# A change to a kernel

A Trainium2 kernel in raw Bass. Each change is traced through the code before it is run; then its result is given, and at the end why.

## The inputs

From the reference program:

~~~python
kernel_name = 'mk_gps_d2_gnn_r8_24d7ae'
~~~

The reference program's inputs, by name, type and shape:

~~~text
x: float32 [1250, 768]
src: int32 [40000]
dst: int32 [40000]
edge_weight: float32 [40000]
L0_gnn_W1: float32 [768, 768]
L0_gnn_a_src1: float32 [8, 96]
L0_gnn_a_dst1: float32 [8, 96]
L0_gnn_b1: float32 [768]
L0_gnn_W2: float32 [768, 768]
L0_gnn_a_src2: float32 [1, 768]
L0_gnn_a_dst2: float32 [1, 768]
L0_gnn_b2: float32 [768]
L0_mix_W_qkv: float32 [2304, 768]
L0_mix_W_proj: float32 [768, 768]
L0_mix_b_proj: float32 [768]
L0_ffn_Wg: float32 [768, 8]
L0_ffn_W1: float32 [8, 768, 384]
L0_ffn_b1: float32 [8, 384]
L0_ffn_W2: float32 [8, 384, 768]
L0_ffn_b2: float32 [8, 768]
L1_gnn_Wd: float32 [768, 24]
L1_gnn_bd: float32 [24]
L1_gnn_Wu: float32 [24, 768]
L1_gnn_bu: float32 [768]
L1_gnn_W1: float32 [768, 256]
L1_gnn_b1: float32 [256]
L1_gnn_W2: float32 [256, 768]
L1_gnn_b2: float32 [768]
L1_mix_w_qkv: float32 [768, 2304]
L1_mix_w_proj: float32 [768, 768]
L1_mix_ln_in_g: float32 [768]
L1_mix_ln_in_b: float32 [768]
L1_mix_ln_out_g: float32 [768]
L1_mix_ln_out_b: float32 [768]
L1_ffn_w1: float32 [256, 768, 16]
L1_ffn_w2: float32 [768, 256, 16]
~~~

## The kernel

This version passes the check below. Parts that the changes do not touch are left out, as marked.

~~~python
from contextlib import ExitStack
import concourse.bass as bass
from concourse import mybir
ALU = mybir.AluOpType
ACT = mybir.ActivationFunctionType
AXX = mybir.AxisListType.X
F32 = mybir.dt.float32
I32 = mybir.dt.int32
BF16 = mybir.dt.bfloat16
FP16 = mybir.dt.float16
STAGE = 99
NODES, D, EDGES = 1250, 768, 40000
P = 128
TILE = 125
NT = NODES // TILE
KT = D // P
HALF = D // 2
HEADS, HC = 8, D // 8
FH, FD = 12, 64
EXP, DF = 8, 384
HID = 256
RANK = 24
NCP = 16
LN_EPS = 1e-5
SPAN = 0.2
SPLINE_H = 8.0 / 13.0
# ... lines 27 to 40 stand in the diff
FRING = 6
ORDER = (0, 3, 1, 2)
TAU = 256
NTAU = (2 * NODES + EXP * (TAU - 1)) // TAU
FULL = -(-NODES // TAU)
def make_plan():
# ... lines 47 to 58 left out
    def token_major(name, w0, w1):
        a, b = piece(*w0), piece(*w1)
        for i in range(NT):
            packet(name, i)
        used(a, b)
# ... lines 64 to 160 left out
def build(nc: bass.Bass, A, out):
    packets, pieces, last = make_plan()
    with ExitStack() as ctx:
        def sem(name):
            return ctx.enter_context(nc.semaphore(name))
        R_ACC, R_XT, R_CT, R_AA, R_H, R_WS = 7680, 7500, 7680, 12800, 7760, 7680
        arena = ctx.enter_context(nc.sbuf_tensor("arena", [P, R_ACC + R_XT + R_CT + R_AA + R_H + R_WS], F32))
        small = ctx.enter_context(nc.sbuf_tensor("small", [P, 2080], F32))
        ps = ctx.enter_context(nc.psum_tensor("ps", [P, 4, 1024], F32))
# ... lines 170 to 172 left out
        xt_r = region(R_ACC, R_XT)
        ct_r = region(R_ACC + R_XT, R_CT)
        aa_r = region(R_ACC + R_XT + R_CT, R_AA)
        h_r = region(R_ACC + R_XT + R_CT + R_AA, R_H)
        ws_r = region(R_ACC + R_XT + R_CT + R_AA + R_H, R_WS)
        acc = acc_r.rearrange("p (t d) -> p t d", t=NT)[0:TILE]
        xT = xt_r[:, 0:KT * NODES].rearrange("p (k n) -> p k n", k=KT)
        H = h_r[0:TILE, 0:NT * D].rearrange("p (t d) -> p t d", t=NT)
        at = [0]
# ... lines 182 to 185 left out
        ident = cut(128)
# ... lines 187 to 203 left out
        flagf = cut(4)
        flagi = cut(2).bitcast(I32)
# ... lines 206 to 211 left out
        onesc = cut(1)
        eo = [0]
        def ecut(n):
            eo[0] += n
            assert eo[0] <= R_XT
            return xt_r[:, eo[0] - n:eo[0]]
        iota_src = ecut(625).bitcast(FP16)
        src_c = ecut(ECOLS)
# ... lines 220 to 242 stand in the diff
        negA = aa_r[0:TILE, 0:6250].bitcast(BF16).rearrange("p (t n) -> p t n", t=NT)
        negX = xt_r[0:TILE, 0:6250].bitcast(BF16).rearrange("p (t n) -> p t n", t=NT)
        dummy = aa_r[0:TILE, 6300:6300 + 625].bitcast(BF16)
        arow = aa_r[0:TILE, 7000:7000 + 2 * D].rearrange("p (w d) -> p w d", w=2)
        prod = aa_r[0:TILE, 8560:8560 + 2 * D].rearrange("p (w d) -> p w d", w=2)
        srow = aa_r[0:TILE, 10200:10200 + 2500].rearrange("p (b n) -> p b n", b=2)
        drow = xt_r[0:TILE, 0:5000].rearrange("p (b w n) -> p b w n", b=2, w=2)
        e2 = xt_r[0:TILE, 5000:7500].rearrange("p (b n) -> p b n", b=2)
        O = ws_r[0:TILE, 0:NT * D].rearrange("p (t d) -> p t d", t=NT)
# ... lines 252 to 265 left out
        before = rcut(P)
# ... lines 267 to 330 left out
        def ev(name):
            if name not in events:
                events[name] = sem("ev_" + name)
            return events[name]
# ... lines 335 to 344 left out
        class Tally:
            def __init__(self, engine, semaphore):
                self.engine, self.semaphore, self.n = engine, semaphore, 0
            def step(self, ins):
                ins.then_inc(self.semaphore, 1)
                self.n += 1
                return ins
            def settle(self):
                self.engine.wait_ge(self.semaphore, self.n)
        def take(engine, *key):
            g = packets[key]
            engine.wait_ge(packet_ready, g + 1)
            return g
        def give(ins, g):
            ins.then_inc(slot_free[g % 4], 1)
        def gone(engine, *key):
            g = packets[key]
            for q in range(max(0, g - 3), g + 1):
                engine.wait_ge(slot_free[q % 4], q // 4 + 1)
        def emptied(engine, *key):
            g = packets[key]
            engine.wait_ge(slot_free[g % 4], g // 4 + 1)
        block = ctx.enter_context(nc.Block())
        @block.sync
        def _(sp):
            def load(dst, src, name):
                sp.dma_start(dst, src, allow_slow_non_contiguous=(name == "cols")).then_inc(ev(name), 16)
            sp.wait_ge(ev("raw_filled"), 1)
            for a, t in enumerate((A["src"], A["dst"], A["edge_weight"])):
                t = t.bitcast(F32) if a < 2 else t
                full = t[0:2 * P * P].rearrange("(r p e) -> p r e", r=2, p=P)
# ... lines 376 to 382 stand in the diff
            for w, n in enumerate(("in_g", "in_b", "out_g", "out_b")):
                load(gb_c[:, w, :], A["L1_mix_ln_" + n].rearrange("(k p) -> p k", p=P), "cols")
            load(rowb[0:TILE], A["L0_mix_b_proj"].partition_broadcast(TILE), "rowb")
            def square(t, lo):
                return t[:, lo:lo + HALF].rearrange("(k p) n -> p k n", p=P)
            WT = {"mWk": (A["mixT"], D), "mWv": (A["mixT"], 2 * D), "mWq": (A["mixT"], 0), "mWp": (A["projT"], 0),
                  "gW1": (A["L0_gnn_W1"], 0), "gW2": (A["L0_gnn_W2"], 0),
                  "vWq": (A["L1_mix_w_qkv"], 0), "vWk": (A["L1_mix_w_qkv"], D), "vWv": (A["L1_mix_w_qkv"], 2 * D),
                  "vWp": (A["L1_mix_w_proj"], 0)}
            order = sorted(pieces, key=pieces.get)
            def send(key):
                n = pieces[key]
                if n >= 3:
                    sp.wait_ge(packet_ready, last[order[n - 3]] + 1)
                name = key[0]
                if name in WT:
                    t, lo = WT[name]
                    dst, src = wslot[n % 3].rearrange("p (k n) -> p k n", k=KT), square(t, lo + HALF * key[1])
                elif name == "cW1":
                    dst = wslot[n % 3][:, 0:KT * HID].rearrange("p (k n) -> p k n", k=KT)
                    src = A["L1_gnn_W1"].rearrange("(k p) n -> p k n", p=P)
                elif name == "cW2":
                    dst = wslot[n % 3][:, 0:2 * D].rearrange("p (k n) -> p k n", k=2)
                    src = A["L1_gnn_W2"].rearrange("(k p) n -> p k n", p=P)
                sp.dma_start(dst, src).then_inc(piece_in[n % 3], 16)
# ... lines 408 to 417 stand in the diff
            sp.wait_ge(ev("mo_done"), 1)
            load(arow[:, 0, :], A["L0_gnn_a_src1"].rearrange("h c -> (h c)").partition_broadcast(TILE), "arow")
            load(arow[:, 1, :], A["L0_gnn_a_dst1"].rearrange("h c -> (h c)").partition_broadcast(TILE), "arow")
            for key in order[8:10]:
                send(key)
# ... lines 423 to 436 stand in the diff
            sp.wait_ge(packet_ready, packets["agg2", NT - 1] + 1)
            def expert(t):
                e = sp.value_load(eidi[0:1, t:t + 1], min_val=0, max_val=EXP - 1)
                if t >= 2:
                    sp.wait_ge(packet_ready, packets["sh", t - 2, 2] + 1)
                sp.dma_start(w1s[t % 2], A["L0_ffn_W1"][bass.ds(e, 1)].rearrange("e (k p) n -> p (e k) n", p=P))\
# ... lines 443 to 479 left out
            for key in order:
                if key[0] == "kW1":
                    n = pieces[key]
                    if n >= 3:
# ... lines 484 to 486 left out
                        else:
                            sp.wait_ge(packet_ready, last[order[n - 3]] + 1)
# ... lines 489 to 493 left out
                    if key == ("kW1", 0, 0):
                        sp.wait_ge(packet_ready, packets["T", "x4", NT - 1] + 1)
# ... lines 496 to 510 left out
            for i in range(NT):
                sp.wait_ge(ev("final"), i + 1)
                sp.dma_start(outv[:, i, :], acc[:, i, :]).then_inc(ev("out"), 16)
            sp.wait_ge(ev("out"), 16 * NT)
        @block.gpsimd
        def _(pool):
            own = Tally(pool, pool_step)
            own.step(pool.memset(raw[:, 0:2, :, :].bitcast(I32), -1))
            own.step(pool.memset(raw[:, 2, :, :], 0.0))
            own.step(pool.memset(ident, 0.0))
            own.settle()
            pool.memset(onesc, 1.0).then_inc(ev("raw_filled"), 1)
            own.step(pool.affine_select(out=ident, in_=ident, compare_op=ALU.not_equal, fill=1.0, base=0,
                                        pattern=[[-1, P]], channel_multiplier=1))
            own.settle()
# ... lines 526 to 534 stand in the diff
            own.step(pool.memset(zero16, 0.0))
            own.step(pool.memset(folds[:, 0:1], -4.0))
# ... lines 537 to 566 stand in the diff
            own.step(pool.memset(upto, 1.0))
            own.step(pool.iota(sizes, [[TAU, FULL]], base=0, channel_multiplier=0,
                               allow_small_or_imprecise_dtypes=True))
            own.step(pool.iota(taus, [[1, NTAU]], base=0, channel_multiplier=0,
                               allow_small_or_imprecise_dtypes=True))
            own.step(pool.memset(past[:, :, 0:1], 1.0))
            own.settle()
            own.step(pool.affine_select(out=before, in_=before, compare_op=ALU.is_gt, fill=0.0, base=0,
                                        pattern=[[1, P]], channel_multiplier=-1))
            own.settle()
            pool.affine_select(out=upto, in_=upto, compare_op=ALU.is_ge, fill=0.0, base=0,
                               pattern=[[1, EXP], [-1, EXP]], channel_multiplier=0).then_inc(ev("tables"), 1)
            pool.wait_ge(ev("slots"), 1)
            pool.wait_ge(ev("ln_xf"), NT)
            for t in range(NT):
                for k in range(2):
                    pool.indirect_dma_start(out=xs_d, out_offset=bass.IndirectOffsetOnAxis(ap=sloti[:, k, t:t + 1], axis=0),
                                            in_=H[:, t, :], in_offset=None).then_inc(ev("scattered"), 16)
# ... lines 585 to 595 left out
        def _(pe):
# ... lines 597 to 606 left out
                return wslot[n % 3]
            pe.wait_ge(ev("consts"), 1)
            pe.wait_ge(ev("edges_f"), 1)
            for a in range(3):
# ... lines 611 to 635 stand in the diff
                    for par in range(2):
# ... lines 637 to 654 stand in the diff
                    g = take_slot("T", s, i)
                    for k in range(KT):
# ... lines 657 to 665 stand in the diff
                        for k in range(KT):
                            mm = pe.matmul(slot(g)[0:TILE, 512 * half:512 * half + HALF],
                                           xt[:, k, i * TILE:i * TILE + TILE], w[:, k, :],
                                           start=(k == 0), stop=(k == KT - 1))
                    ready(mm)
            def columns(g, n, rows, terms):
                lo, w = COLS[n]
                for b in range(2):
                    for t, (stat, mov) in enumerate(terms):
                        mm = pe.matmul(slot(g)[0:rows, 512 * b:512 * b + w], stat,
                                       mov[:, lo + b * w:lo + b * w + w],
                                       start=(t == 0), stop=(t == len(terms) - 1))
                return mm
            def broadcast_row(keys, col):
                for part, key in enumerate(keys):
                    g = take_slot(*key)
                    for q, i in enumerate(range(8) if part == 0 else (8, 9)):
                        mm = pe.matmul(slot(g)[0:TILE, 512 * (q // 4) + TILE * (q % 4):512 * (q // 4) + TILE * (q % 4) + TILE],
                                       col(i).broadcast_to([TILE, TILE]), ident[0:TILE, 0:TILE],
# ... lines 685 to 692 stand in the diff
            for q in range(2):
                g = take_slot("mP", q)
                for p in range(4 * q, min(4 * q + 4, KT)):
                    o = 256 * (p % 4)
                    for i in range(NT):
                        pe.matmul(slot(g)[:, o:o + P], mK[:, i, p * P:p * P + P], H[:, i, p * P:p * P + P],
# ... lines 699 to 703 left out
            pe.wait_ge(ev("P_in"), 1)
# ... lines 705 to 908 left out
            for f in range(KT * NCP):
# ... lines 910 to 913 left out
                for o in range(2):
                    for n in range(2):
                        g = packets["s1", o, n]
                        lo, wd_ = COLS[n]
# ... lines 918 to 939 left out
        def _(act):
            own = Tally(act, act_step)
            def leave(g, dst, src, func=ACT.Copy, **kw):
                give(act.activation(dst, src, func, **kw), g)
            act.wait_ge(ev("flag"), 1)
            flag = act.value_load(flagi[0:1, 0:1], min_val=0, max_val=EDGES)
# ... lines 946 to 954 stand in the diff
                        stage_block(par, bp * 2 + par, SPREAD)
            with act.Else():
                with act.Fori(0, NB // 2) as bp:
                    for par in range(2):
                        stage_block(par, bp * 2 + par, SPREAD * CHUNKS)
# ... lines 960 to 964 left out
            def transposed(s):
                for i in range(NT):
                    g = take(act, "T", s, i)
                    dst = xT[:, :, i * TILE:i * TILE + TILE].rearrange("p (b k) n -> p b k n", b=2)
                    leave(g, dst, banks(g, 375).rearrange("p b (k n) -> p b k n", k=3))
            def rows(dst, *keys):
                g = take(act, *keys[0])
                leave(g, dst[:, 0:1000].rearrange("p (b n) -> p b n", b=2), banks(g, 500)[0:TILE])
                g = take(act, *keys[1])
# ... lines 974 to 990 stand in the diff
                    if p == 0:
                        gone(act, "mk", NT - 1)
                    else:
                        gone(act, "mq", p - 1, n)
                    w = COLS[n][1]
                    act.activation(tE[:, n, 0:2 * w].rearrange("p (b n) -> p b n", b=2), banks(g, w), ACT.Exp)\
                       .then_inc(ev("exp_in"), 1)
            for i in range(NT):
                g = take(act, "h1", i)
                leave(g, H97[:, i, :, 0:HC].rearrange("p (b h) c -> p b h c", b=2),
                      banks(g, HALF)[0:TILE].rearrange("p b (h c) -> p b h c", h=4))
            for h in range(HEADS):
                if h >= 2:
# ... lines 1004 to 1010 stand in the diff
                if n >= 2:
                    act.wait_ge(ev("A_in"), n - 1)
                own.step(act.activation(AT[:, i, :], d[:, 0, :], ACT.Exp, bias=alS[:, i, h:h + 1]))
                act.activation(e2[:, n % 2, :], d[:, 1, :], ACT.Exp, bias=alS2[:, i, h:h + 1])\
# ... lines 1015 to 1073 left out
            for n in range(2):
                g = take(act, "ad", n)
                lo, w = COLS[n]
                leave(g, uT[:, lo:lo + 2 * w].rearrange("p (b n) -> p b n", b=2), banks(g, w)[0:RANK],
                      ACT.Relu, bias=bd_c[0:RANK])
            for f in range(2):
                for n in range(2):
                    g = take(act, "cb", f, n)
                    lo, w = COLS[n]
# ... lines 1083 to 1103 left out
            for q in range(KT * 4):
# ... lines 1105 to 1114 left out
                act.activation(kb_[e], kv_[e], ACT.Relu, bias=onesc, scale=-1.0).then_inc(ev("dist"), 1)
# ... lines 1116 to 1120 left out
            for n in range(2):
                g = take(act, "s1", 0, n)
                lo, w = COLS[n]
# ... lines 1124 to 1126 left out
            for i in range(NT):
# ... lines 1128 to 1140 left out
                act.activation(tb, tv, ACT.Relu, bias=onesc, scale=-1.0).then_inc(ev("dist2"), 1)
# ... lines 1142 to 1147 left out
        def _(dve):
            own = Tally(dve, dve_step)
            def chain(ins):
                own.step(ins)
                own.settle()
            dve.wait_ge(ev("edges"), 16 * 9)
# ... lines 1154 to 1181 stand in the diff
                dve.wait_ge(ev("next_block"), b + 1)
                dve.wait_ge(ev("tiles_done"), free)
                dve.tensor_tensor(oh_dst[:, par, :, 0, :],
                                  dst_c[:, bass.ds(col, SPREAD)].unsqueeze(2).broadcast_to([P, SPREAD, WIN]),
                                  iota_b.unsqueeze(1).broadcast_to([P, SPREAD, WIN]), ALU.is_equal)\
                   .then_inc(ev("dst_plain"), 1)
                dve.wait_ge(ev("dst_plain"), count + 1)
                for k in range(3):
                    ins = dve.tensor_tensor(oh_dst[:, par, :, 1 + k, :], oh_dst[:, par, :, 0, :],
                                            w_c[k][:, bass.ds(col, SPREAD)].unsqueeze(2).broadcast_to([P, SPREAD, WIN]),
                                            ALU.mult)
                ins.then_inc(ev("dst_hot"), 1)
            def sources(col, tile0):
                for u in range(SPREAD):
# ... lines 1196 to 1221 stand in the diff
                own.settle()
                for i in range(NT):
                    own.step(dve.bn_aggr(mv[:, i, :], st[:, i].rearrange("p c s -> p (c s)")))
                own.settle()
                dve.tensor_scalar(stdv, mv[:, :, 1], LN_EPS, None, ALU.add).then_inc(ev("var"), 1)
# ... lines 1227 to 1232 stand in the diff
            def two(a):
                return a.rearrange("p (b n) -> p b n", b=2)
            def add_packet(i, *key, scalar=1.0):
                g = take(dve, *key)
                give(dve.scalar_tensor_tensor(out=two(acc[:, i, :]), in0=banks(g, HALF)[0:TILE], scalar=scalar,
                                              in1=two(acc[:, i, :]), op0=ALU.mult, op1=ALU.add), g)
            rowbs = [0]
            def bias_row():
                rowbs[0] += 1
                dve.wait_ge(ev("rowb"), 16 * rowbs[0])
            def add_bias_row():
                bias_row()
# ... lines 1245 to 1253 stand in the diff
                dve.wait_ge(ev("exp_in"), exps[0])
                chain(dve.tensor_scalar(e, e, 1.0, None, ALU.min))
# ... lines 1256 to 1267 stand in the diff
                for p in range(4 * q, min(4 * q + 4, KT)):
                    for hd in range(2):
                        rows_, o = slice(FD * hd, FD * hd + FD), 256 * (p % 4) + FD * hd
                        own.step(dve.tensor_copy(Pbd[rows_, p, FD * hd:FD * hd + FD], slot(g)[rows_, o:o + FD]))
                        ins = dve.tensor_copy(Kbd[rows_, p, FD * hd:FD * hd + FD], slot(g)[rows_, o + P:o + P + FD])
# ... lines 1273 to 1277 left out
            dve.tensor_copy(rz, stdv).then_inc(ev("P_in"), 1)
            for p in range(KT):
                for n in range(2):
                    lo, w = COLS[n]
                    g = take(dve, "mq", p, n)
                    feature_map(g, tE[:, n, 0:2 * w], qT[:, p % 2, lo:lo + 2 * w])
                for n in range(2):
                    lo, w = COLS[n]
                    gy, gz_ = packets["my", p, n], take(dve, "mz", p, n)
                    r = ct_r[:, 6400 + 640 * n:6400 + 640 * n + 2 * w]
                    if p >= 1:
                        emptied(dve, "my", p - 1, n)
                    give(dve.tensor_scalar(two(r), banks(gz_, w), 1e-6, None, ALU.add), gz_)
                    gone(dve, "mq", p, n)
# ... lines 1292 to 1297 stand in the diff
                add_packet(i, "mo", i)
            gone(dve, "mo", NT - 1)
            dve.tensor_copy(rz, stdv).then_inc(ev("mo_done"), 1)
            attn = [0]
            def logits(hv, nh):
# ... lines 1303 to 1312 left out
                dve.tensor_scalar(alS2[:, :, 0:nh], alS[:, :, 0:nh], SPAN, None, ALU.mult).then_inc(ev("al"), 1)
            def shifts(nh):
# ... lines 1315 to 1321 left out
                dve.scalar_tensor_tensor(out=gD2[:, :, 0:nh], in0=d, scalar=SPAN, in1=m, op0=ALU.mult,
                                         op1=ALU.subtract).then_inc(ev("gD"), 1)
# ... lines 1324 to 1327 left out
            def weigh(n, i):
                dve.wait_ge(ev("E_in"), n + 1)
                chain(dve.tensor_tensor(AT[:, i, :], AT[:, i, :], e2[:, n % 2, :], ALU.max))
                dve.scalar_tensor_tensor(out=AT[:, i, :], in0=AT[:, i, :], scalar=1.0, in1=CT[:, i, 0:NODES],
                                         op0=ALU.min, op1=ALU.mult).then_inc(ev("A_in"), 1)
# ... lines 1333 to 1336 left out
            for j in range(NT):
                for q in range(3):
                    g = take(dve, "neg", j, q)
                    n = 4 if q < 2 else 2
                    src = slot(g)[0:TILE, 0:252].bitcast(FP16).rearrange("p (i n) -> p i n", i=4)[:, 0:n, 0:TILE]
                    dst = negA[:, j, 500 * q:500 * q + TILE * n].rearrange("p (i n) -> p i n", i=n)
# ... lines 1343 to 1373 left out
            for i in range(NT):
                dve.tensor_tensor(O[:, i, :], O[:, i, :], rowb[0:TILE], ALU.add).then_inc(ev("elu_b"), 1)
            dve.wait_ge(ev("elu_b"), NT)
            dve.tensor_copy(rz, stdv).then_inc(ev("rowb_used"), 1)
            for i in range(NT):
                dve.wait_ge(ev("elu_e"), i + 1)
                chain(dve.tensor_scalar(O[:, i, :], O[:, i, :], 0.0, -1.0, ALU.max, ALU.add))
                dve.scalar_tensor_tensor(out=O[:, i, :], in0=aa_r[0:TILE, D * (i % 2):D * (i % 2) + D], scalar=1.0,
                                         in1=O[:, i, :], op0=ALU.min, op1=ALU.add).then_inc(ev("ln_x2"), 1)
# ... lines 1383 to 1426 left out
            dve.tensor_scalar(chosen, rank, 1.5, None, ALU.is_lt).then_inc(ev("chosen"), 1)
# ... lines 1428 to 1455 left out
            dve.wait_ge(ev("cols"), 16 * 7)
# ... lines 1457 to 1484 left out
            dve.wait_ge(ev("cols"), 16 * 7)
            for k in range(KT):
                for n in range(2):
                    g = take(dve, "ah", k, n)
                    lo, w = COLS[n]
# ... lines 1490 to 1538 left out
            def fold(q):
                dve.wait_ge(ev("dist"), q + 1)
                dve.tensor_scalar(kv_[q % 2], kv_[q % 2], 2.0, -2.0, ALU.min, ALU.add).then_inc(ev("pieces2"), 1)
# ... lines 1542 to 1550 left out
            for q in range(KT * 4):
# ... lines 1552 to 1560 left out
                masked(feat[place(f)], x, (r - 5.5) * SPLINE_H, ALU.is_lt, pulse).then_inc(ev("basis"), 1)
                vacant(f + 1)
                masked(feat[place(f + 1)], x, (r + 2.5) * SPLINE_H, ALU.is_ge, pulse).then_inc(ev("basis"), 1)
# ... lines 1564 to 1569 left out
                masked(feat[place(f + 2)], x, (r - 1.5) * SPLINE_H, ALU.is_lt, inner).then_inc(ev("basis"), 1)
                dve.wait_ge(ev("basis"), f + 3)
                masked(inner, x, (r - 1.5) * SPLINE_H, ALU.is_ge, inner).then_inc(ev("basis"), 1)
            for n in range(2):
                g = take(dve, "s1", 1, n)
                lo, w = COLS[n]
# ... lines 1576 to 1581 left out
            for i in range(NT):
                fs = tfeat[i % 2]
                dve.wait_ge(ev("dist2"), i + 1)
                dve.tensor_scalar(tv, tv, 2.0, -2.0, ALU.min, ALU.add).then_inc(ev("pieces3"), 1)
# ... lines 1586 to 1592 left out
                masked(fs[0], ts, -4.0, ALU.is_lt, tnq).then_inc(ev("basis2"), 1)
                masked(fs[1], ts, 4.0, ALU.is_ge, tnq).then_inc(ev("basis2"), 1)
                chain(masked(fs[3], tw, 4.0, ALU.is_lt, tnq))
                masked(fs[2], ts, 0.0, ALU.is_lt, fs[3]).then_inc(ev("basis2"), 1)
                dve.wait_ge(ev("basis2"), 4 * i + 3)
                masked(fs[3], ts, 0.0, ALU.is_ge, fs[3]).then_inc(ev("basis2"), 1)
# ... lines 1599 to 1608 left out
def kernel(**inputs):
# ... lines 1610 to 1614 left out
    arrays, A = {}, {}
# ... lines 1616 to 1618 left out
    for n, a in laid.items():
        arrays[f"in_{n}_dram"] = a
        A[n] = nc.dram_tensor(f"in_{n}_dram", a.shape, _mybir.dt.from_np(a.dtype), kind="ExternalInput").ap()
    A["spill_w"] = nc.dram_tensor("spill_w", (TILE, NT, NODES_P), F32).ap()
    A["spill_n"] = nc.dram_tensor("spill_n", (TILE, NT, NODES), BF16).ap()
# ... lines 1624 to 1627 left out
~~~

## The check

Each version is built for the chip and then run in the instruction-level simulator with its race detector on. The run must end, and the outputs must be finite and agree with the reference within bounds. A version can fail by a data race, a semaphore race, a deadlock, NaN or inf, wrong values, a read of memory that it has not written, or a refusal by the build. The simulator fills memory that was never written with NaN and refuses most reads of bytes that still belong to an earlier tile. The race detector takes semaphore waits and drains, with what follows from them, as order. Queue order serves between TensorE's matmuls and transposes, except in the row-tile case below; on another engine it does not order a compute instruction's write after an earlier compute instruction's read, whatever the distance. It also counts as data races, when nothing orders them, two engines on one PSUM bank and 32-partition quadrant, reads included; two matmuls from different row tiles of one tiling mode into one bank and quadrant; and two Pool instructions in which different Q7 cores both read or both write the same 16 partitions, the cores being counted from each operand's start partition. A wait on an engine's compute instruction covers its earlier compute instructions. Most reads of SBUF or PSUM bytes last written under another tensor's name are refused, padding included.

## Change 1, to the kernel above

~~~diff
--- before.py
+++ after.py
@@ -27,14 +27,13 @@
 FAR = -1.0e30
 COLS = [(0, 312), (624, 313)]
 ET = -(-EDGES // P)
-WIN = 32
+WIN = 38
 NB = 40
-NODES_P = WIN * NB
-TB = EDGES * WIN // NODES // P
-PRE = 4
-SPREAD = 16
-CHUNKS = -(-ET // SPREAD)
-ECOLS = PRE + 3 * P
+NODES_P = 1280
+LAST = NODES_P - WIN
+SPREAD = 8
+CHUNKS = NB
+ECOLS = 3 * P
 KINDS = 4
 RING = 8
 CREDIT = 32
@@ -220,23 +219,31 @@
         dst_c = ecut(ECOLS)
         w_c = [ecut(ECOLS // 2).bitcast(BF16) for _ in range(3)]
         w_f = ecut(ECOLS)
-        hi_row = ecut(ECOLS)
         viol = ecut(ECOLS)
+        iota_0 = ecut(WIN)
+        iota_b = ecut(WIN)
+        zero16 = ecut(256).bitcast(BF16)
+        base = ecut(NB + 1)
+        shift = ecut(NB)
+        basei = ecut(NB).bitcast(I32)
+        grid = ecut(NB)
+        stage0 = eo[0]
         raw = ecut(9 * P).rearrange("p (a r e) -> p a r e", a=3, r=3)
         rawf = ecut(9 * P).rearrange("p (a r e) -> p a r e", a=3, r=3)
-        iota_b = ecut(WIN)
-        zero16 = ecut(256).bitcast(BF16)
+        ecut(2 * NT * KINDS * WIN - 18 * P)
+        stage = xt_r[0:TILE, stage0:stage0 + 2 * NT * KINDS * WIN].rearrange("p (b j k w) -> p b j k w", b=2, j=NT, k=KINDS)
         oh_src = h_r[:, 0:RING * 625].bitcast(FP16).rearrange("p (s n) -> p s n", s=RING)
-        oh_dst = h_r[:, 5000:5000 + 2048].bitcast(BF16).rearrange("p (b t k w) -> p b t k w", b=2, t=SPREAD, k=KINDS)
-        stage = ws_r[0:TILE, 0:2560].rearrange("p (b j k w) -> p b j k w", b=2, j=NT, k=KINDS)
+        oh_dst = h_r[:, 5000:5000 + SPREAD * KINDS * WIN].bitcast(BF16)\
+            .rearrange("p (b t k w) -> p b t k w", b=2, t=SPREAD, k=KINDS)
         CT = ct_r[0:TILE, 0:6400].bitcast(FP16).rearrange("p (t n) -> p t n", t=NT)
         WA = aa_r[0:TILE, :].rearrange("p (t n) -> p t n", t=NT)
-        mK = aa_r[0:TILE, 0:NT * D].rearrange("p (t d) -> p t d", t=NT)
+        mK = acc
         yT = aa_r[:, 0:KT * NODES].rearrange("p (k n) -> p k n", k=KT)
-        qT = aa_r[:, 7680:7680 + 2500].rearrange("p (b n) -> p b n", b=2)
-        tE = aa_r[:, 10180:10180 + 1536].rearrange("p (b n) -> p b n", b=2)
-        Pbd = aa_r[:, 11716:11716 + 768].rearrange("p (k m) -> p k m", k=KT)
-        Kbd = ws_r[:, 6912:6912 + 768].rearrange("p (k m) -> p k m", k=KT)
+        qT = aa_r[:, 7500:7500 + 2500].rearrange("p (b n) -> p b n", b=2)
+        tE = aa_r[:, 10000:10000 + 1252].rearrange("p (b n) -> p b n", b=2)
+        tK = [ws_r[0:TILE, 6912:6912 + D], ct_r[0:TILE, 6400:6400 + D]]
+        Pbd = aa_r[:, 11252:11252 + 768].rearrange("p (k m) -> p k m", k=KT)
+        Kbd = aa_r[:, 12020:12020 + 768].rearrange("p (k m) -> p k m", k=KT)
         AT = aa_r[0:TILE, 0:NT * NODES].rearrange("p (t n) -> p t n", t=NT)
         H97 = h_r[0:TILE, 0:NT * HEADS * (HC + 1)].rearrange("p (t h c) -> p t h c", t=NT, h=HEADS)
         H769 = h_r[0:TILE, 0:NT * (D + 1)].rearrange("p (t c) -> p t c", t=NT)
@@ -376,7 +383,9 @@
                 load(raw[:, a, 0:2, :], full, "edges")
                 load(raw[0:56, a, 2, :], t[2 * P * P:312 * P].rearrange("(p e) -> p e", p=56), "edges")
                 load(raw[56:57, a, 2, 0:64], t[312 * P:EDGES].rearrange("(p e) -> p e", p=1), "edges")
-            load(acc, A["x"].rearrange("(t p) d -> p t d", p=TILE), "x")
+            rows_x = A["x"].rearrange("(t p) d -> p t d", p=TILE)
+            load(acc[0:120], rows_x[0:120], "x")
+            load(acc[120:TILE], rows_x[120:TILE], "x")
             load(eb1, A["L0_ffn_b1"].rearrange("e (f p) -> p e f", p=P), "cols")
             load(bu_c, A["L1_gnn_bu"].rearrange("(k p) -> p k", p=P), "cols")
             load(bd_c[0:RANK], A["L1_gnn_bd"].rearrange("(k p) -> p k", p=RANK), "cols")
@@ -408,10 +417,17 @@
             sp.wait_ge(ev("consts"), 1)
             load(xs_d.rearrange("(p q) (c n) -> p (q c) n", p=P, c=3),
                  zero16.bitcast(F32).unsqueeze(1).broadcast_to([P, 3 * NTAU * TAU // P, 256]), "xs_zero")
+            for key in order[0:3]:
+                send(key)
             sp.wait_ge(ev("adj_all"), 1)
-            sp.wait_ge(ev("xs_zero"), 16)
-            sp.dma_start(A["spill_w"], WA).then_inc(ev("spill"), 16)
-            for key in order[0:8]:
+            sp.dma_start(A["spill_w"][0:120], WA[0:120]).then_inc(ev("spill"), 16)
+            sp.dma_start(A["spill_w"][120:TILE], WA[120:TILE]).then_inc(ev("spill"), 16)
+            for key in order[3:7]:
+                send(key)
+            sp.wait_ge(ev("P_in"), 1)
+            load(acc[0:120], rows_x[0:120], "x_back")
+            load(acc[120:TILE], rows_x[120:TILE], "x_back")
+            for key in order[7:8]:
                 send(key)
             sp.wait_ge(ev("rowb_used"), 1)
             load(rowb[0:TILE], A["L0_gnn_b2"].partition_broadcast(TILE), "rowb")
@@ -423,14 +439,14 @@
             sp.wait_ge(ev("rowb_used"), 2)
             load(rowb[0:TILE], A["L0_gnn_b1"].partition_broadcast(TILE), "rowb")
             sp.wait_ge(ev("neg_done"), 1)
-            sp.dma_start(A["spill_n"], negA).then_inc(ev("spill"), 16)
+            sp.dma_start(A["spill_n"], negA).then_inc(ev("spill_neg"), 16)
             sp.wait_ge(packet_ready, packets["T", "x2", NT - 1] + 1)
             for key in order[10:12]:
                 send(key)
             load(arow[:, 0, :], A["L0_gnn_a_src2"].rearrange("h c -> (h c)").partition_broadcast(TILE), "arow")
             load(arow[:, 1, :], A["L0_gnn_a_dst2"].rearrange("h c -> (h c)").partition_broadcast(TILE), "arow")
             sp.wait_ge(packet_ready, packets["h2", NT - 1] + 1)
-            sp.wait_ge(ev("spill"), 32)
+            sp.wait_ge(ev("spill_neg"), 16)
             load(negX, A["spill_n"], "neg_back")
             load(wg, A["L0_ffn_Wg"].rearrange("(k p) e -> p k e", p=P), "wg")
             load(eb2, A["L0_ffn_b2"], "wg")
@@ -526,9 +542,9 @@
             own.step(pool.tensor_copy(ident16, ident))
             own.step(pool.iota(iota_src, [[1, NODES]], base=0, channel_multiplier=0,
                                allow_small_or_imprecise_dtypes=True))
-            own.step(pool.iota(iota_b, [[1, WIN]], base=0, channel_multiplier=0,
+            own.step(pool.iota(iota_0, [[1, WIN]], base=0, channel_multiplier=0,
                                allow_small_or_imprecise_dtypes=True))
-            own.step(pool.iota(hi_row[:, 0:376], [[WIN, 47], [0, 8]], base=WIN, channel_multiplier=0,
+            own.step(pool.iota(grid, [[WIN, NB]], base=0, channel_multiplier=0,
                                allow_small_or_imprecise_dtypes=True))
             own.step(pool.iota(centre, [[-2, NCP]], base=15, channel_multiplier=0,
                                allow_small_or_imprecise_dtypes=True))
@@ -537,30 +553,35 @@
             own.step(pool.memset(folds[:, 1:2], -2.0))
             own.settle()
             pool.tensor_scalar(centre, centre, 0.5, 0.0, ALU.mult, ALU.add).then_inc(ev("consts"), 1)
-            pool.sem_inc(ev("staged"), 2)
+            pool.sem_inc(ev("staged"), 4)
             pool.sem_inc(ev("unstaged"), 2)
-            pool.sem_inc(ev("next_block"), 1)
             pool.sem_inc(ev("tiles_done"), CREDIT)
+            own.step(pool.memset(ct_r[0:TILE, 0:6400], 0.0))
+            own.step(pool.memset(aa_r[0:TILE, :], 0.0))
+            own.settle()
+            for i in range(NT):
+                own.step(pool.tensor_copy(WA[:, i, i * TILE:i * TILE + TILE], ident[0:TILE, 0:TILE]))
+            own.settle()
             flag = None
             pool.wait_ge(ev("flag"), 1)
             flag = pool.value_load(flagi[0:1, 0:1], min_val=0, max_val=EDGES)
             def unstage(b, par, done):
-                c = bass.ds(b * WIN, WIN)
-                pool.wait_ge(ev("staged"), done + 3)
+                at = pool.value_load(basei[0:1, bass.ds(b, 1)], min_val=0, max_val=LAST)
+                c = bass.ds(at, WIN)
+                pool.wait_ge(ev("staged"), done * 2 + 6)
                 k = stage[:, par]
-                pool.tensor_copy(CT[:, :, c], k[:, :, 0, :]).then_inc(ev("unst_a"), 1)
                 pool.tensor_tensor(k[:, :, 3, :], k[:, :, 3, :], k[:, :, 2, :], ALU.add).then_inc(ev("unst_b"), 1)
+                pool.tensor_tensor(CT[:, :, c], CT[:, :, c], k[:, :, 0, :], ALU.add).then_inc(ev("unst_a"), 1)
                 pool.wait_ge(ev("unst_b"), done + 1)
+                pool.tensor_tensor(k[:, :, 3, :], k[:, :, 3, :], k[:, :, 1, :], ALU.add).then_inc(ev("unst_c"), 1)
                 pool.wait_ge(ev("unst_a"), done + 1)
-                pool.tensor_tensor(WA[:, :, c], k[:, :, 3, :], k[:, :, 1, :], ALU.add).then_inc(ev("unstaged"), 1)
+                pool.wait_ge(ev("unst_c"), done + 1)
+                pool.wait_ge(ev("unstaged"), done + 2)
+                pool.tensor_tensor(WA[:, :, c], WA[:, :, c], k[:, :, 3, :], ALU.add).then_inc(ev("unstaged"), 1)
             with pool.Fori(0, NB // 2) as bp:
                 for par in range(2):
                     unstage(bp * 2 + par, par, bp * 2 + par)
             pool.wait_ge(ev("unstaged"), NB + 2)
-            for i in range(NT):
-                own.step(pool.tensor_tensor(WA[:, i, i * TILE:i * TILE + TILE], WA[:, i, i * TILE:i * TILE + TILE],
-                                            ident[0:TILE, 0:TILE], ALU.add))
-            own.settle()
             pool.memset(flagf[0:1, 2:3], 0.0).then_inc(ev("adj_all"), 1)
             pool.wait_ge(packet_ready, packets["h2", NT - 1] + 1)
             own.step(pool.memset(before, 1.0))
@@ -611,25 +632,33 @@
                 for r in range(3):
                     last_mm = pe.transpose(ps[:, a, r * P:r * P + P], rawf[:, a, r, :], ident)
                 last_mm.then_inc(ev("edges_t"), 1)
+            pe.wait_ge(ev("dst_in"), 1)
+            pe.matmul(ps[:, 3, 0:NB], onesc[0:1].broadcast_to([1, P]),
+                      dst_c[0:1, 0:NB * SPREAD].rearrange("p (g t) -> p g t", t=SPREAD)[:, :, 0],
+                      start=True, stop=True).then_inc(ev("firsts"), 1)
             pe.wait_ge(ev("viol"), 1)
-            pe.matmul(ps[0:1, 3, 0:1], flagf[:, 0:1], onesc, start=True, stop=True).then_inc(ev("flag_sum"), 1)
+            pe.matmul(ps[:, 3, 512:513], onesc.broadcast_to([P, P]), flagf[:, 0:1],
+                      start=True, stop=True).then_inc(ev("flag_sum"), 1)
             pe.wait_ge(ev("flag"), 1)
             flag = pe.value_load(flagi[0:1, 0:1], min_val=0, max_val=EDGES)
-            def edge_tiles(par, tile0):
+            def bank(par, q):
+                return ps[0:TILE, 2 * par + q // 2, 512 * (q % 2):512 * (q % 2) + 512]
+            def edge_tiles(par, tile0, fresh):
                 for u in range(SPREAD):
                     pe.wait_ge(ev("src_hot"), tile0 + (u + 1))
                     s = u % RING
                     for j in range(NT):
-                        bank = 2 * (2 * par + j // 8) + (j % 8) // 4
-                        o = ps[0:TILE, 2 * par + j // 8, (j % 8) * P:(j % 8) * P + P]
-                        mm = pe.matmul(o, oh_src[:, s, j * TILE:j * TILE + TILE], oh_dst[:, par, u, :, :],
-                                       start=False, stop=False, skip_group_check=True)
+                        o = KINDS * WIN * (j % 3)
+                        mm = pe.matmul(bank(par, j // 3)[:, o:o + KINDS * WIN], oh_src[:, s, j * TILE:j * TILE + TILE],
+                                       oh_dst[:, par, u, :, :], start=(fresh and u == 0 and j % 3 == 0), stop=False,
+                                       skip_group_check=True)
                     mm.then_inc(ev("tiles_done"), 1)
             def open_block(par, b):
-                pe.wait_ge(ev("staged"), b + 1)
-                for q in range(3):
-                    pe.matmul(ps[0:TILE, 2 * par + q // 2, 512 * (q % 2):512 * (q % 2) + (512 if q < 2 else 256)],
-                              zero16[:, 0:TILE], zero16[:, 0:512 if q < 2 else 256], start=True, stop=False,
+                pe.wait_ge(ev("staged"), b * 2 + 2)
+            def clear(par):
+                for q in range(4):
+                    w = KINDS * WIN * (3 if q < 3 else 1)
+                    pe.matmul(bank(par, q)[:, 0:w], zero16[:, 0:TILE], zero16[:, 0:w], start=True, stop=False,
                               skip_group_check=True)
             with pe.If(flag == 0):
                 with pe.Fori(0, NB // 2) as bp:
@@ -637,18 +666,18 @@
                         b = bp * 2 + par
                         open_block(par, b)
                         pe.wait_ge(ev("dst_hot"), b + 1)
-                        edge_tiles(par, b * SPREAD)
+                        edge_tiles(par, b * SPREAD, True)
             with pe.Else():
                 with pe.Fori(0, NB // 2) as bp:
                     for par in range(2):
                         b = bp * 2 + par
                         open_block(par, b)
+                        clear(par)
                         with pe.Fori(0, CHUNKS) as ch:
                             n = b * CHUNKS + ch
                             pe.wait_ge(ev("dst_hot"), n + 1)
-                            edge_tiles(par, n * SPREAD)
-            pe.wait_ge(ev("staged"), NB + 2)
-            pe.wait_ge(ev("adj_all"), 1)
+                            edge_tiles(par, n * SPREAD, False)
+            pe.wait_ge(ev("staged"), 2 * NB + 4)
             def transposes(s, src, event):
                 for i in range(NT):
                     pe.wait_ge(ev(event), i + 1)
@@ -657,9 +686,11 @@
                         o = slot(g)[:, 512 * (k // 3) + TILE * (k % 3):512 * (k // 3) + TILE * (k % 3) + TILE]
                         mm = pe.transpose(o, src[:, i, k * P:k * P + P], ident[0:TILE, 0:TILE])
                     ready(mm)
-            def token_major(name, xt, w0, w1, kt=KT, cols=HALF):
+            def token_major(name, xt, w0, w1, after=None):
                 a, b = weights(*w0), weights(*w1)
                 for i in range(NT):
+                    if after:
+                        emptied(pe, "T", after, i)
                     g = take_slot(name, i)
                     for half, w in enumerate((a, b)):
                         w = w.rearrange("p (k n) -> p k n", k=KT)
@@ -685,8 +716,7 @@
                                        start=True, stop=True)
                     ready(mm)
             transposes("xn", H, "ln_xn")
-            gone(pe, "T", "xn", NT - 1)
-            token_major("mk", xT, ("mWk", 0), ("mWk", 1))
+            token_major("mk", xT, ("mWk", 0), ("mWk", 1), after="xn")
             token_major("mv", xT, ("mWv", 0), ("mWv", 1))
             gone(pe, "mk", NT - 1)
             gone(pe, "mv", NT - 1)
@@ -946,9 +976,12 @@
             def stage_block(par, b, tiles):
                 act.wait_ge(ev("unstaged"), b + 1)
                 act.wait_ge(ev("tiles_done"), (b + 1) * tiles + CREDIT)
-                src = ps[0:TILE, 2 * par:2 * par + 2, :].rearrange("p s n -> p (s n)")[:, 0:NT * P]
-                act.activation(stage[:, par].rearrange("p j k w -> p (j k w)"), src, ACT.Copy)\
+                src = ps[0:TILE, 2 * par:2 * par + 2, :].rearrange("p s (b n) -> p (s b) n", b=2)
+                dst = stage[:, par].rearrange("p j k w -> p (j k w)")
+                w = KINDS * WIN
+                act.activation(dst[:, 0:9 * w].rearrange("p (b n) -> p b n", b=3), src[:, 0:3, 0:3 * w], ACT.Copy)\
                    .then_inc(ev("staged"), 1)
+                act.activation(dst[:, 9 * w:10 * w], src[:, 3, 0:w], ACT.Copy).then_inc(ev("staged"), 1)
             with act.If(flag == 0):
                 with act.Fori(0, NB // 2) as bp:
                     for par in range(2):
@@ -974,17 +1007,18 @@
                 leave(g, dst[:, 1000:1250], slot(g)[0:TILE, 0:250])
             root()
             act.wait_ge(ev("xs_zero"), 16)
+            act.wait_ge(ev("adj_all"), 1)
             transposed("xn")
-            act.wait_ge(ev("spill"), 16)
             for i in range(NT):
                 g = take(act, "mk", i)
                 if i >= 2:
                     gone(act, "mk", i - 2)
-                act.activation(tE[0:TILE, i % 2, 0:D].rearrange("p (b n) -> p b n", b=2),
+                act.activation(tK[i % 2].rearrange("p (b n) -> p b n", b=2),
                                banks(g, HALF)[0:TILE], ACT.Exp).then_inc(ev("exp_in"), 1)
             for i in range(NT):
                 g = take(act, "mv", i)
                 leave(g, H[:, i, :].rearrange("p (b n) -> p b n", b=2), banks(g, HALF)[0:TILE])
+            act.wait_ge(ev("spill"), 32)
             for p in range(KT):
                 for n in range(2):
                     g = take(act, "mq", p, n)
@@ -1004,7 +1038,7 @@
                     act.wait_ge(ev("smx"), h - 1)
                 rows(srow[:, h % 2, :], ("srow", h, 0), ("srow", h, 1))
             act.wait_ge(ev("gD"), 1)
-            act.wait_ge(ev("spill"), 32)
+            act.wait_ge(ev("spill_neg"), 16)
             def exponentials(n, i, h, d, reuse):
                 if reuse is not None:
                     act.wait_ge(*reuse)
@@ -1154,28 +1188,40 @@
             for a in range(2):
                 own.step(dve.tensor_copy(rawf[:, a], raw[:, a].bitcast(I32)))
             dve.tensor_copy(rawf[:, 2], raw[:, 2]).then_inc(ev("edges_f"), 1)
-            own.step(dve.memset(src_c[:, 0:PRE], -1.0))
-            own.step(dve.memset(dst_c[:, 0:PRE], -1.0))
-            own.step(dve.memset(w_f[:, 0:PRE], 0.0))
+            own.settle()
             dve.wait_ge(ev("edges_t"), 3)
-            for a, c in enumerate((src_c, dst_c, w_f)):
-                own.step(dve.tensor_copy(c[:, PRE:ECOLS], ps[:, a, 0:3 * P]))
+            dve.tensor_copy(dst_c, ps[:, 1, 0:3 * P]).then_inc(ev("dst_in"), 1)
+            own.step(dve.tensor_copy(src_c, ps[:, 0, 0:3 * P]))
+            own.step(dve.tensor_copy(w_f, ps[:, 2, 0:3 * P]))
             own.settle()
             chain(dve.tensor_copy(w_c[0], w_f))
             chain(dve.tensor_tensor(w_f, w_f, w_c[0], ALU.subtract))
             chain(dve.tensor_copy(w_c[1], w_f))
             chain(dve.tensor_tensor(w_f, w_f, w_c[1], ALU.subtract))
             chain(dve.tensor_copy(w_c[2], w_f))
+            def grouped(a):
+                return a[:, 0:NB * SPREAD].rearrange("p (g t) -> p g t", t=SPREAD)
             dve.wait_ge(ev("consts"), 1)
-            lo, hi = PRE, PRE + ET
-            chain(dve.tensor_tensor(w_f[:, lo:hi], dst_c[:, lo:hi], hi_row[:, lo:hi], ALU.subtract))
-            chain(dve.tensor_scalar(viol[:, lo:hi], w_f[:, lo:hi], 0.0, None, ALU.is_ge))
-            chain(dve.tensor_scalar(hi_row[:, lo:hi], w_f[:, lo:hi], -2.0 * WIN, None, ALU.is_lt))
-            chain(dve.tensor_tensor(viol[:, lo:hi], viol[:, lo:hi], hi_row[:, lo:hi], ALU.add))
-            chain(dve.memset(viol[64:P, hi - 1:hi], 0.0))
-            dve.tensor_reduce(flagf[:, 0:1], viol[:, lo:hi], AXX, ALU.add).then_inc(ev("viol"), 1)
+            dve.wait_ge(ev("dst_in"), 1)
+            dve.wait_ge(ev("firsts"), 1)
+            chain(dve.tensor_scalar(base[:, 0:NB], ps[:, 3, 0:NB], float(LAST), None, ALU.min))
+            chain(dve.tensor_tensor(grouped(viol), grouped(dst_c), base[:, 0:NB].unsqueeze(2).broadcast_to([P, NB, SPREAD]),
+                                    ALU.subtract))
+            chain(dve.tensor_scalar(grouped(w_f), grouped(viol), 0.0, None, ALU.is_lt))
+            chain(dve.tensor_scalar(grouped(viol), grouped(viol), float(WIN), None, ALU.is_ge))
+            chain(dve.tensor_tensor(grouped(viol), grouped(viol), grouped(w_f), ALU.add))
+            chain(dve.memset(viol[64:P, ET - 1:ET], 0.0))
+            dve.tensor_reduce(flagf[:, 0:1], viol[:, 0:ET], AXX, ALU.add).then_inc(ev("viol"), 1)
             dve.wait_ge(ev("flag_sum"), 1)
-            dve.tensor_copy(flagi[0:1, 0:1], ps[0:1, 3, 0:1]).then_inc(ev("flag"), 1)
+            chain(dve.tensor_scalar(flagf[:, 1:2], ps[:, 3, 512:513], 0.0, None, ALU.is_gt))
+            chain(dve.tensor_tensor(shift, grid, base[:, 0:NB], ALU.subtract))
+            chain(dve.scalar_tensor_tensor(out=base[:, 0:NB], in0=shift, scalar=flagf[:, 1:2], in1=base[:, 0:NB],
+                                           op0=ALU.mult, op1=ALU.add))
+            own.step(dve.memset(base[:, NB:NB + 1], 0.0))
+            chain(dve.tensor_scalar(shift, base[:, 0:NB], float(LAST), None, ALU.min))
+            chain(dve.tensor_copy(basei, shift))
+            dve.tensor_scalar(iota_b, iota_0, base[:, 0:1], None, ALU.add).then_inc(ev("next_block"), 1)
+            dve.tensor_copy(flagi[0:1, 0:1], ps[0:1, 3, 512:513]).then_inc(ev("flag"), 1)
             dve.wait_ge(ev("flag"), 1)
             flag = dve.value_load(flagi[0:1, 0:1], min_val=0, max_val=EDGES)
             def destinations(par, col, count, free, b):
@@ -1196,26 +1242,26 @@
                     dve.wait_ge(ev("tiles_done"), tile0 + (u + 1 - RING + CREDIT))
                     dve.tensor_scalar(oh_src[:, u % RING, :], iota_src, src_c[:, bass.ds(col + u, 1)], None,
                                       ALU.is_equal).then_inc(ev("src_hot"), 1)
-            def next_block():
-                dve.tensor_scalar(iota_b, iota_b, float(WIN), None, ALU.add).then_inc(ev("next_block"), 1)
+            def next_block(b):
+                dve.tensor_scalar(iota_b, iota_0, base[:, bass.ds(b + 1, 1)], None, ALU.add).then_inc(ev("next_block"), 1)
             with dve.If(flag == 0):
                 with dve.Fori(0, NB // 2) as bp:
                     for par in range(2):
                         b = bp * 2 + par
-                        destinations(par, b * TB, b, b * SPREAD - SPREAD + CREDIT, b)
-                        next_block()
-                        sources(b * TB, b * SPREAD)
+                        destinations(par, b * SPREAD, b, b * SPREAD - SPREAD + CREDIT, b)
+                        next_block(b)
+                        sources(b * SPREAD, b * SPREAD)
             with dve.Else():
                 with dve.Fori(0, NB // 2) as bp:
                     for par in range(2):
                         b = bp * 2 + par
                         with dve.Fori(0, CHUNKS) as ch:
                             n = b * CHUNKS + ch
-                            destinations(par, ch * SPREAD + PRE, n, n * SPREAD + CREDIT, b)
-                            sources(ch * SPREAD + PRE, n * SPREAD)
-                        next_block()
+                            destinations(par, ch * SPREAD, n, n * SPREAD + CREDIT, b)
+                            sources(ch * SPREAD, n * SPREAD)
+                        next_block(b)
             norms = [0]
-            def layer_norm(s, src, dst):
+            def layer_norm(s, src, dst, free=None):
                 for i in range(NT):
                     for c in range(2):
                         own.step(dve.bn_stats(st[:, i, c, :], src[:, i, c * HALF:c * HALF + HALF]))
@@ -1227,6 +1273,8 @@
                 norms[0] += 1
                 dve.wait_ge(ev("std"), norms[0])
                 chain(dve.reciprocal(rstd, stdv))
+                if free:
+                    dve.wait_ge(*free)
                 for i in range(NT):
                     dve.tensor_scalar(dst[:, i, :], src[:, i, :], mv[:, i, 0:1], rstd[:, i:i + 1],
                                       ALU.subtract, ALU.mult).then_inc(ev("ln_" + s), 1)
@@ -1245,9 +1293,8 @@
                 dve.tensor_tensor(acc, acc, rowb[0:TILE].unsqueeze(1).broadcast_to([TILE, NT, D]), ALU.add)\
                    .then_inc(ev("rowb_used"), 1)
                 dve.wait_ge(ev("rowb_used"), rowbs[0])
-            dve.wait_ge(ev("x"), 16)
-            dve.wait_ge(ev("adj_all"), 1)
-            layer_norm("xn", acc, H)
+            dve.wait_ge(ev("x"), 32)
+            layer_norm("xn", acc, H, free=(ev("staged"), 2 * NB + 4))
             exps = [0]
             def feature_map(g, e, dst):
                 exps[0] += 1
@@ -1256,12 +1303,13 @@
                 w = e.shape[-1] // 2
                 give(dve.scalar_tensor_tensor(out=two(dst), in0=banks(g, w)[0:e.shape[0]], scalar=0.0, in1=two(e),
                                               op0=ALU.max, op1=ALU.add), g)
-            dve.wait_ge(ev("spill"), 16)
+            dve.wait_ge(ev("ln_xn"), NT)
+            for i in range(NT):
+                g = take(dve, "mk", i)
+                feature_map(g, tK[i % 2], mK[:, i, :])
+            dve.wait_ge(ev("spill"), 32)
             own.step(dve.memset(Pbd, 0.0))
             own.step(dve.memset(Kbd, 0.0))
-            for i in range(NT):
-                g = take(dve, "mk", i)
-                feature_map(g, tE[0:TILE, i % 2, 0:D], mK[:, i, :])
             own.settle()
             for q in range(2):
                 g = take(dve, "mP", q)
@@ -1292,6 +1340,7 @@
                     dve.wait_ge(slot_free[gz_ % 4], gz_ // 4 + 1)
                     chain(dve.reciprocal(r, r))
                     give(dve.tensor_tensor(two(yT[:, p, lo:lo + 2 * w]), banks(gy, w), two(r), ALU.mult), gy)
+            dve.wait_ge(ev("x_back"), 32)
             add_bias_row()
             add_bias_row()
             for i in range(NT):
~~~

### Trace

1. Hunks in order.
- Constants: WIN 38, NODES_P 1280, LAST 1242, SPREAD 8, CHUNKS 40, ECOLS 384, PRE gone.
- Layout: `base`, `shift`, `basei`, `grid`, `iota_0` cut from `xt_r`; `stage` moves onto `raw`/`rawf`; `mK = acc`; `qT`, `tE`, `Pbd`, `Kbd` move; new `tK`.
- SP: `x` and `spill_w` split 120+5 partitions; three early weight sends; `x_back` after `P_in`; new `spill_neg`.
- Pool: `staged` starts at 4; CT and WA zeroed, identity first; `unstage` accumulates at dynamic `at`; new `unst_c`.
- PE: `firsts` into bank 6, flag sum into bank 7; four banks per parity; `fresh`/`clear`; `adj_all` and `gone(T, xn)` waits dropped; `after="xn"`.
- ACT: two copies per block; `adj_all` wait; `tK`; `spill` 32.
- DVE: window bases, `next_block(b)`, `free`, and waits on `ln_xn`, `spill`, `x_back`.

2. Space. The `ecut` sum is 625+384+384+576+384+384 = 2737, then +38+38+256+41+40+40+40 = 3230 = `stage0`. `stage` is 2·10·4·38 = 3040 and ends at 6270 ≤ 7500. `oh_dst` is 1216 words = 2432 bf16 = 2·8·4·38 and starts at 5000, where `oh_src` (8·625) ends. In `aa_r`: `yT` 0:7500, `qT` 7500:10000, `tE` 10000:11252 (626 each, 2w = 624 or 626), `Pbd` to 12020, `Kbd` to 12788 ≤ 12800. Arena sizes are unchanged.

3. Prologue on PSUM. The transposes fill banks 0, 2 and 4. PE waits `dst_in` and writes `ps[:, 3, 0:40]` (bank 6) while DVE reads banks 0 and 4, so the banks differ. `onesc` is a Pool write earlier than `consts`, which PE has waited. DVE reads bank 6 after `firsts` and bank 7 after `flag_sum`. Its last PSUM read carries `flag`, which PE waits before any edge matmul. `dst_c` is reread on DVE only after its own `dst_in` wait. `basei` is chained before `flag`, and Pool's `value_load` follows `flag`. `base[:, 40]`, read by `next_block(39)`, is memset and settled by the next `chain`.

4. Is `stage` written over live edge data? `raw` is read by DVE (`edges_f`) and `rawf` by the PE transposes. ACT's first copy waits `tiles_done` ≥ 8+32, from later PE matmuls, which covers both.

5. `staged` counts: 4 + 2 per block. PE block b waits 2b+2: b=0 → 2 and b=1 → 4 (the preset), b=2 → 6 (block 0 copied), b=39 → 80 (block 37 copied). Pool waits 2·done+6: 6 for block 0, 84 for block 39. The final value is 2·40+4 = 84. ACT waits `unstaged` b+1, meaning block b−2 is released; its first wait is met by a Pool increment issued after the `staged` preset. Parity 0 uses banks 0–3 and parity 1 banks 4–7, so ACT's copy of block b and PE's matmuls of block b+1 touch different banks; within a parity the `tiles_done` and `staged` waits order them.

6. Accumulation flags. j=0,1,2 land at columns 0, 152 and 304 of one bank, ending at 456 ≤ 512; j=9 sits alone in the fourth bank. The Trainium skill, "PSUM — Partial Sum Buffer", states that a first matmul clears the written bits of the whole bank on its quadrants, and that later groups on disjoint columns then overwrite. At u=0, j=0 clears and j=1,2 overwrite; u=1..7 add. ACT reads 0:456 of three banks and 0:152 of the fourth, all written. In the `Else` branch `clear` writes zeros over the same widths, within the 512 columns of `zero16`.

7. One-hot buffers. `free` = 8(b−1)+32 means block b−2, the previous user of that parity, is finished. With RING = SPREAD = 8, the wait tile0+u+1−8+32 releases slot u from the previous block. `next_block(b)` rewrites `iota_b` after `dst_plain` ≥ count+1 has covered the read. The first `next_block` increment now comes from DVE, so b=0 waits 1.

8. Overlapping windows on Pool. CT of block b follows the previous trip's `unst_a` wait, and WA of block b waits `unstaged` done+2, the previous WA add. `k[:, :, 3, :]` is ordered by `unst_b`, then `unst_c`. All operands start at partition 0, so each core keeps its own partitions. The zeroing and identity copies are settled before the loop. `at` ≤ 1242 gives an end ≤ 1280, the width of CT and WA.

9. Values. Block b holds columns 8b..8b+7; block 39 starts at column 312, edge 39936, a real edge. Padding is −1 and matches no iota ≥ 0; `viol` masks `[64:P, 312]` and sums 0:313. Any edge outside its window sets the flag, and `base` becomes `grid`. Blocks 0..32 then cover nodes 0..1253; blocks 33..39 use iota ≥ 1254, match nothing, and add zeros at the clamped 1242. Both branches give the full adjacency.

10. Dropped waits. `H` overlays the one-hots, and the normalise waits `staged` 84, which follows the last `tiles_done`. PE's transposes wait the same 84 before reusing PSUM. `xT` covers all of `xt_r`: ACT waits `adj_all` (Pool's `stage` and `basei` reads), `xs_zero` (the DMA reading `zero16`), and each T packet follows `ln_xn` (DVE's earlier reads). `mk` tile i reads `xT` columns of tile i only, released by `emptied(pe, "T", "xn", i)`; by i=9 all are covered for `mv`. Other callers of `token_major` are left out.

11. `mK = acc`. DVE writes it after `ln_xn` ≥ 10, its own reads of `acc`. `x_back` waits `P_in`, issued after DVE took both `mP` packets, whose matmuls read `mK`. `add_bias_row` follows `x_back` 32, and `x` 32 counts both loads.

12. `tK`. `tK[0]` takes the old `Kbd` bytes, `ws_r` 6912:7680, beyond three 2304-word pieces; the `wslot` definition is left out. ACT rewrites after `gone(act, "mk", i - 2)`. `r` overlaps `tK[1]`; does its write overtake DVE's read at i=9? The `own.settle()` on the later `Kbd` memset covers that earlier read. `Pbd`, `Kbd`, `qT` and `yT` follow DVE's `spill` 32, and `tE` follows ACT's `spill` 32, so the spill of WA is complete before it is overwritten.

13. A cycle through SP? The spill is issued right after `adj_all`. `order[3]` waits the last packet of `order[0]`, which needs ACT (`adj_all`) and DVE (no `spill` wait until after `mk`). The keys of WT put K and V first, so `order[6]` waits on piece 3, used before `mP`, and `P_in` needs no piece past 3; the plan itself is left out. `spill_neg` has one DMA and two waits of 16. The readback of `spill_w` is left out.

14. Forecast. No printed line leaves an access unordered, a count unmet or a shape out of range, so a pass is expected. The riskiest new access is the reuse of `acc` for `mK` and its reload, closed by `dve.wait_ge(ev("ln_xn"), NT)`, `sp.wait_ge(ev("P_in"), 1)` and `dve.wait_ge(ev("x_back"), 32)`. Next come the overlapping CT/WA adds, closed by the `unst_a` and `unstaged` waits.

Verdict before the run: it passes the check (chance of passing: 77 in 100).

### Result

The version passed the check. It also gave the right result on a Trainium2 chip.

## Why change 1 passed

A near version read memory that it had not written, or went out of bounds:

~~~text
RuntimeError: Attempt to read data for sbuf tensor arena (id: 6) accessed memory that's partially uninitialized
~~~

From that version to this one:

~~~diff
--- before.py
+++ after.py
@@ -1208,7 +1208,7 @@
             chain(dve.tensor_tensor(grouped(viol), grouped(dst_c), base[:, 0:NB].unsqueeze(2).broadcast_to([P, NB, SPREAD]),
                                     ALU.subtract))
-            chain(dve.tensor_scalar(w_f, viol, 0.0, None, ALU.is_lt))
-            chain(dve.tensor_scalar(viol, viol, float(WIN), None, ALU.is_ge))
-            chain(dve.tensor_tensor(viol, viol, w_f, ALU.add))
+            chain(dve.tensor_scalar(grouped(w_f), grouped(viol), 0.0, None, ALU.is_lt))
+            chain(dve.tensor_scalar(grouped(viol), grouped(viol), float(WIN), None, ALU.is_ge))
+            chain(dve.tensor_tensor(grouped(viol), grouped(viol), grouped(w_f), ALU.add))
             chain(dve.memset(viol[64:P, ET - 1:ET], 0.0))
             dve.tensor_reduce(flagf[:, 0:1], viol[:, 0:ET], AXX, ALU.add).then_inc(ev("viol"), 1)
~~~

The fragile place is the new window test on `viol`. Its first writer is the subtract into `grouped(viol)`, which covers `a[:, 0:NB * SPREAD]`, 40·8 = 320 columns. The buffer is `ecut(ECOLS)`, 3·128 = 384 columns, so 64 columns are never written. The near version ran `dve.tensor_scalar(w_f, viol, 0.0, None, ALU.is_lt)` over all 384. The message names only `arena`, "partially uninitialized"; this instruction is likely the read, being the first of the three to touch columns 320:384. `w_f` is not the culprit, since `dve.tensor_copy(w_f, ps[:, 2, 0:3 * P])` fills it whole.

This version wraps all three instructions in `grouped(...)`, so reads match the write. The later `memset` of column 312 and `tensor_reduce` over `viol[:, 0:ET]`, 313 columns, stay inside 320. In the kernel before the change every access to `viol` stayed within `lo:hi`.

The rule comes from the check and the message: the simulator refuses most reads that are wider than what was written; the widths come from the code. On a chip the near version would likely have been harmless, since the reduce ignores the tail (not run).

The other risk, `mK = acc`, is closed by the waits on `ln_xn`, `P_in` and `x_back`.

The trace in hindsight. The forecast was right. Steps 5, 6, 8, 10 and 11 decided it: the `staged` counts 2, 4, 6, 80 and 84, the bank columns ending at 456, and the reload waits all recount correctly. Step 9 touched `viol` only for its mask and sum, and did not set the 320 written columns against the 384 allocated, the place where the near version broke. Steps 10, 12 and 13 rested on left-out lines: other callers of `token_major`, the `wslot` size behind "three 2304-word pieces", and the plan's order, guessed from the keys of WT. The pass settles these: no overlap with `tK[0]` was reported and no cycle through SP arose.

To carry over. When a scratch buffer's first writer uses a view narrower than its allocation, compare the width of every later read with the columns written, including elementwise steps whose tail is never used.
